# Attention stage: shift rows prepared per pair of units, pair-interleaved query buffers, one key-0 value load per batch, longer score lag

A Trainium2 kernel in raw Bass, reviewed for correctness before it was run.

## The reference

~~~python
import numpy as np
import jax
import jax.numpy as jnp
def _softmax(x, axis=-1):
    return jax.nn.softmax(x, axis=axis)
def _gelu(x):
    return jax.nn.gelu(x, approximate=True)
def _silu(x):
    return jax.nn.silu(x)
def _sigmoid(x):
    return jax.nn.sigmoid(x)
def _layernorm(x, axis=-1, eps=1e-05):
    m = jnp.mean(x, axis=axis, keepdims=True)
    v = jnp.var(x, axis=axis, keepdims=True)
    return (x - m) / jnp.sqrt(v + eps)
def _scatter_add(tgt, idx, src, axis=0):
    return tgt.at[idx].add(src)
def _segment_sum(src, seg, n):
    return jax.ops.segment_sum(src, seg, n)
kernel_name = 'mk_seq_preln_d1_jaxref_r4_96f8ed'
def setup_inputs(seed: int=0):
    np.random.seed(seed)
    _w = jnp.asarray
    def _L0_attn_setup():
        import jax, jax.numpy as jnp
        import numpy as np
        B, T, D = (2, 512, 256)
        H = 16
        HD = D // H
        WINDOW = 128
        N_GLOBAL = 1
        SCALE = 1.0 / np.sqrt(HD)
        def _attend_mask(T):
            idx = jnp.arange(T)
            dist = jnp.abs(idx[:, None] - idx[None, :])
            attend = dist <= WINDOW
            glb = idx < N_GLOBAL
            attend = attend | glb[:, None] | glb[None, :]
            return attend
        key = jax.random.key(seed)
        ks = jax.random.split(key, 5)
        scale_w = 1.0 / np.sqrt(D)
        return {'x': jax.random.normal(ks[0], (B, T, D), dtype=jnp.float32), 'Wq': jax.random.normal(ks[1], (D, D), dtype=jnp.float32) * scale_w, 'Wk': jax.random.normal(ks[2], (D, D), dtype=jnp.float32) * scale_w, 'Wv': jax.random.normal(ks[3], (D, D), dtype=jnp.float32) * scale_w, 'Wo': jax.random.normal(ks[4], (D, D), dtype=jnp.float32) * scale_w}
    _L0_attn_in = _L0_attn_setup()
    def _L0_ffn_setup():
        import jax, jax.numpy as jnp
        import numpy as np
        def _bitlinear(x, w_latent):
            scale = jax.lax.stop_gradient(jnp.clip(jnp.mean(jnp.abs(w_latent), axis=1, keepdims=True), 1e-05, None))
            tern = jnp.clip(jnp.round(w_latent / scale), -1.0, 1.0)
            w = w_latent + jax.lax.stop_gradient(tern - w_latent)
            return x @ (w * scale).T
        key = jax.random.key(seed)
        ks = jax.random.split(key, 6)
        dim, hidden, rank = (256, 1024, 16)
        B, S = (4, 1024)
        x = jax.random.normal(ks[0], (B, S, dim), dtype=jnp.float32)
        w_fc = 0.02 * jax.random.normal(ks[1], (hidden, dim), dtype=jnp.float32)
        w_proj = 0.02 * jax.random.normal(ks[2], (dim, hidden), dtype=jnp.float32)
        u = 0.02 * jax.random.normal(ks[3], (hidden, rank), dtype=jnp.float32)
        v = 0.02 * jax.random.normal(ks[4], (rank, dim), dtype=jnp.float32)
        fast_b = jax.random.normal(ks[5], (rank, rank), dtype=jnp.float32)
        gate = jnp.float32(0.05)
        return {'x': x, 'fast_b': fast_b, 'w_fc': w_fc, 'w_proj': w_proj, 'u': u, 'v': v, 'gate': gate}
    _L0_ffn_in = _L0_ffn_setup()
    _d = {'L0_attn_x': _L0_attn_in['x'], 'L0_attn_Wq': _L0_attn_in['Wq'], 'L0_attn_Wk': _L0_attn_in['Wk'], 'L0_attn_Wv': _L0_attn_in['Wv'], 'L0_attn_Wo': _L0_attn_in['Wo'], 'L0_ffn_fast_b': _L0_ffn_in['fast_b'], 'L0_ffn_w_fc': _L0_ffn_in['w_fc'], 'L0_ffn_w_proj': _L0_ffn_in['w_proj'], 'L0_ffn_u': _L0_ffn_in['u'], 'L0_ffn_v': _L0_ffn_in['v'], 'L0_ffn_gate': _L0_ffn_in['gate']}
    _x0 = _d['L0_attn_x']
    _d['L0_attn_x'] = jax.random.normal(jax.random.fold_in(jax.random.key(seed), 1), (4, 2048, 256), dtype=_x0.dtype)
    del _x0
    return _d
def reference(L0_attn_x, L0_attn_Wq, L0_attn_Wk, L0_attn_Wv, L0_attn_Wo, L0_ffn_fast_b, L0_ffn_w_fc, L0_ffn_w_proj, L0_ffn_u, L0_ffn_v, L0_ffn_gate):
    def _L0_attn_ref(x, Wq, Wk, Wv, Wo):
        import jax, jax.numpy as jnp
        import numpy as np
        B, T, D = (2, 512, 256)
        H = 16
        HD = D // H
        WINDOW = 128
        N_GLOBAL = 1
        SCALE = 1.0 / np.sqrt(HD)
        def _attend_mask(T):
            idx = jnp.arange(T)
            dist = jnp.abs(idx[:, None] - idx[None, :])
            attend = dist <= WINDOW
            glb = idx < N_GLOBAL
            attend = attend | glb[:, None] | glb[None, :]
            return attend
        Bb, Tt, Dd = x.shape
        q = (x @ Wq.T).reshape(Bb, Tt, H, HD).transpose(0, 2, 1, 3)
        k = (x @ Wk.T).reshape(Bb, Tt, H, HD).transpose(0, 2, 1, 3)
        v = (x @ Wv.T).reshape(Bb, Tt, H, HD).transpose(0, 2, 1, 3)
        attend = _attend_mask(Tt)
        logits = jnp.einsum('bhqd,bhkd->bhqk', q, k) * SCALE
        logits = jnp.where(attend[None, None, :, :], logits, -jnp.inf)
        weights = jax.nn.softmax(logits, axis=-1)
        weights = jnp.nan_to_num(weights)
        out = jnp.einsum('bhqk,bhkd->bhqd', weights, v)
        out = out.transpose(0, 2, 1, 3).reshape(Bb, Tt, Dd)
        return out @ Wo.T
    def _L0_ffn_ref(x, fast_b, w_fc, w_proj, u, v, gate):
        import jax, jax.numpy as jnp
        import numpy as np
        def _bitlinear(x, w_latent):
            scale = jax.lax.stop_gradient(jnp.clip(jnp.mean(jnp.abs(w_latent), axis=1, keepdims=True), 1e-05, None))
            tern = jnp.clip(jnp.round(w_latent / scale), -1.0, 1.0)
            w = w_latent + jax.lax.stop_gradient(tern - w_latent)
            return x @ (w * scale).T
        h = _bitlinear(x, w_fc) + gate * (x @ v.T @ fast_b.T @ u.T)
        r = jnp.maximum(h, 0.0)
        return _bitlinear(r * r, w_proj)
    x = L0_attn_x
    x = x + _L0_attn_ref(_layernorm(x, axis=-1), L0_attn_Wq, L0_attn_Wk, L0_attn_Wv, L0_attn_Wo)
    x = x + _L0_ffn_ref(_layernorm(x, axis=-1), L0_ffn_fast_b, L0_ffn_w_fc, L0_ffn_w_proj, L0_ffn_u, L0_ffn_v, L0_ffn_gate)
    return x
_drawn_inputs = setup_inputs
def setup_inputs(seed=0):
    import zlib
    import numpy as np
    out = dict(_drawn_inputs(seed))
    spreads = {}
    factors = {'L0_ffn_fast_b': 8.0, 'L0_ffn_u': 8.0, 'L0_ffn_v': 8.0}
    for name, (base, spread) in spreads.items():
        noise = np.random.default_rng([zlib.crc32(name.encode()), seed]).standard_normal(out[name].shape)
        drawn = base * np.exp(spread * noise) if base else spread * noise
        out[name] = jnp.asarray(drawn.astype(out[name].dtype))
    for name, factor in factors.items():
        out[name] = (out[name] * factor).astype(out[name].dtype)
    return out
~~~

## The kernel before

This version passed the check below.

Parts that the change does not touch are left out, as marked.

~~~python
from contextlib import ExitStack
import numpy as np
import concourse.bass as bass
from concourse import mybir
ACT = mybir.ActivationFunctionType
ALU = mybir.AluOpType
AX = mybir.AxisListType
F32 = mybir.dt.float32
F32R = mybir.dt.float32r
BF16 = mybir.dt.bfloat16
P = 128
B, T, D = 4, 2048, 256
H, HD = 16, 16
HID = 1024
RANK = 16
MH = HID // P
N = B * T
KT = D // P
GT = 512
TB = GT // P
G = N // GT
GB = T // GT
VW = HD + 1
VROW = H * VW
EPS = 1e-5
QSCALE = 1.0 / float(np.sqrt(HD))
NEG = -3.0e38
TWO_ONES = float(np.array([0x3F803F80], np.uint32).view(np.float32)[0])
DMA = 16
HIGH, MID, LOW = 0, 1, 2
PLACE = ({HIGH: 0, MID: 1, LOW: 2}, {LOW: 0, MID: 1, HIGH: 2})
PARTS = 3
SLOTS = 6
SINGLES = ((MID, HIGH, HIGH), (HIGH, MID, HIGH))
SLOT_ROWS = SLOTS * HD
SHIFT_ROWS = 3
NQ = 4
UPG = H // NQ
UNITS = G * UPG
UPB = GB * UPG
P0_BUFS = 2 * UPG
Q_BUFS = 6
PRELOADED = 2
KPITCH = P + 1
KGT = TB * KPITCH
KROW = T // P * KPITCH
SUB = 32
SUBS = GT // SUB
QUADS = P // SUB
WINDOW = 2 * P + SUB + 2
BAND_DONE = 1 + 1 + 2 * QUADS
# ... lines 52 to 69 left out
class Norm:
    def __init__(self, nc, ctx, name, outer=None, powers=0):
        self.powers = powers
        def sb(n, shape):
            return ctx.enter_context(nc.sbuf_tensor(f"{name}_{n}", shape, F32))
# ... lines 75 to 85 left out
        self.s_step, self.s_sd, self.s_back, self.s_shift, self.s_scaled, self.s_power = (
            (outer or ctx).enter_context(nc.semaphore(f"{name}_{n}")) for n in ("step", "sd", "back", "shift", "scaled", "power"))
# ... lines 88 to 198 left out
def stage_project(nc, x, attn_w, q_dram, k_dram, va_dram, o_dram, weights, sh):
    NB, QR, VS = T // P, 32, VROW + VW
    with ExitStack() as ctx:
        def sb(name, shape, dt=F32):
            return ctx.enter_context(nc.sbuf_tensor(f"p_{name}", shape, dt))
        def sem(name):
            return ctx.enter_context(nc.semaphore(f"p_{name}"))
# ... lines 206 to 237 left out
        banks = [ctx.enter_context(nc.psum_tensor(f"p_bank{i}", [P, GT], F32)) for i in range(8)]
# ... lines 239 to 259 left out
        STORES = PARTS
        MASKS = 3 * KT + 3 + 1 + B
# ... lines 262 to 264 left out
        LN, LF, LT, LP = 1, 2, 3, 4
# ... lines 266 to 473 left out
        def _(act):
# ... lines 475 to 483 left out
            def body(at):
# ... lines 485 to 495 left out
                def v(b):
                    act.wait_ge(s_v, q.g * TB + b + 1)
                    act.activation(va[:, bass.ds(q.g * TB + b, 1), :].rearrange("p a (h e) -> p (a h) e", e=VW)
                                   [:, :, 0:HD],
                                   v_bank[b % 2][:, 0:D + H].rearrange("p (h e) -> p h e", e=HD),
                                   ACT.Copy).then_inc(s_vout, 1)
                if t:
                    wait(act, s_t, (t.g - 2) * KT + KT)
# ... lines 504 to 524 left out
                if t and t.g == 0:
                    act.wait_ge(s_wlo, 1)
                    act.activation(wq_t[:].rearrange("p k n -> p (k n)"), w_bank[0][:], ACT.Copy).then_inc(s_whi, 1)
                if t:
                    wait(act, s_v, (t.g - 2) * TB + TB)
                    for k in range(KT):
                        act.wait_ge(s_t, t.g * KT + k + 1)
                        act.activation(xt_hi[:, t.par, k, :], t_bank[k][:], ACT.Copy).then_inc(s_hi, 1)
                if q:
                    mid(0)
# ... lines 535 to 559 left out
        def _(dve):
# ... lines 561 to 578 left out
            dve.wait_ge(s_x0v, 8)
            dve.tensor_scalar(x0n[:], x0[:], x0_mv[:, 0:1], x0_rs[:], ALU.subtract, ALU.mult).then_inc(s_x0v, 1)
            def w_low(w):
                dve.wait_ge(s_whi, (1, 3)[w])
# ... lines 583 to 590 left out
            def body(at):
# ... lines 592 to 595 left out
                def rest_of(u):
                    dve.wait_ge(s_high, q.g * 4 + u + 1)
                    wait(dve, s_low, (q.g - 1) * 4 + u + 1)
                    if u < KT:
                        ins = dve.scalar_tensor_tensor(out=rest[:, u, :], in0=qk_bank[u][:], scalar=QSCALE,
                                                       in1=q_parts[:, q.par, u, PLACE[0][HIGH], :],
                                                       op0=ALU.mult, op1=ALU.subtract)
                    else:
                        ins = dve.tensor_tensor(rest[:, u, :].rearrange("p (n e) -> p n e", e=P), blocks(qk_bank[u]),
                                                part_of(q, u, HIGH), ALU.subtract)
                    ins.then_inc(s_rest, 1)
                if q and q.g == 0:
                    dve.wait_ge(s_whi, 4)
                    dve.tensor_tensor(wv_lo[:, 0, :, 0:D], w_bank[2][:].rearrange("p (k n) -> p k n", k=KT),
                                      wv_hi[:, 0, :, 0:D].bitcast(F32), ALU.subtract).then_inc(s_wlo, 1)
                    dve.wait_ge(s_chi, 1)
                    dve.tensor_tensor(wv_lo[:, :, :, D:D + H],
                                      c_bank[:, 0:KT * B * H].rearrange("p (k b h) -> p b k h", k=KT, b=B),
                                      wv_hi[:, :, :, D:D + H].bitcast(F32), ALU.subtract).then_inc(s_clo, 1)
                if q:
                    rest_of(0)
# ... lines 617 to 627 left out
                if t:
                    for k in range(KT):
                        dve.wait_ge(s_hi, t.g * KT + k + 1)
                        dve.tensor_tensor(xt_lo[:, t.par, k, :], t_bank[k][:],
                                          xt_hi[:, t.par, k, :].bitcast(F32), ALU.subtract).then_inc(s_lo, 1)
                if first:
                    norm.blocks(dve, xb[:, n.ring], n, (1,))
# ... lines 635 to 642 left out
                if q and q.of_batch == 1 and q.batch:
                    dve.wait_ge(s_vout, q.batch * GB * TB)
                    token_maxima(q.batch - 1)
            for i in range(LT):
# ... lines 647 to 660 left out
            dve.tensor_tensor(q0_d[:], head_of[:].unsqueeze(2).broadcast_to([P, KT, B, H]),
                              q0[:].unsqueeze(3).broadcast_to([P, KT, B, H]), ALU.mult).then_inc(s_x0v, 1)
            w_low(1)
            dve.wait_ge(s_x[2], DMA)
# ... lines 665 to 670 left out
            dve.wait_ge(s_rpe, 1)
            dve.tensor_reduce(m_neg[:], turn_bank[0:B * H, 0:P], AX.X, ALU.max, negate=True).then_inc(s_rv, 1)
            dve.wait_ge(s_rv, 2)
            dve.tensor_scalar(m_diag[:], ident[0:B * H, 0:B * H], m_neg[:, 0:1], None, ALU.mult).then_inc(s_rv, 1)
# ... lines 675 to 683 left out
            dve.wait_ge(s_mask, MASKS)
            dve.reciprocal(rden[:], sum_bank[:, HD:VW]).then_inc(s_rv, 1)
            dve.wait_ge(s_rv, 5)
            dve.scalar_tensor_tensor(out=picked[:].rearrange("p h e -> p (h e)"), in0=sum_bank[:, 0:VROW],
# ... lines 688 to 693 left out
    def __init__(self, n):
        self.n, self.i = n, n % UPB
        self.gi, self.hq, self.batch = self.i // UPG, n % UPG, n // UPB
        self.g, self.gpar = n // UPG, n // UPG % 2
        self.p0, self.q, self.upar, self.uhalf = n % P0_BUFS, n % Q_BUFS, n % 2, n // 2
        self.ghalf = self.g // 2
def march(body, lags):
    for i in range(UNITS + lags):
        body(lambda lag, i=i: Unit(i - lag) if 0 <= i - lag < UNITS else None)
SCORE_TILES = ((0, 0, 1, 0, 3), (0, 3, 4, 3, 1),
               (1, 0, 0, 0, 2), (1, 2, 3, 2, 2),
               (2, 0, -1, 0, 1), (2, 1, 2, 1, 3))
HEAD_COLS = 3 * GT
CUT_AHEAD, CUT_BEHIND, CUT_STEP = 0, 2, 3
SUM_ORDER = (1, -1, 2, 4, 0, 3)
CHUNK_COLS = ((0, 2 * GT), (2 * GT, HEAD_COLS))
CHUNKS = 2 * NQ
TILES = SUBS
TURN_BANKS = 4
MASKED = 2 * TB * KPITCH
KEY0 = P
L_MAX, L_SHIFT, L_SCORE, L_SUM, L_OUT = 2, 3, 4, 5, 6
STORES = (3 * QUADS, 2 * QUADS)
BEFORE_TILES = (("score", 0), ("score", 1))
AFTER_TILE = (
    (), (("score", 2),), (), (), (("score", 3), ("score", 4), ("score", 5)),
    (), (), (("sum", 0),), (("score", 6), ("score", 7), ("sum", 1)),
    (), (("sum", 2),), (("score", 8), ("score", 9), ("score", 10)),
    (), (), (("sum", 3), ("score", 11), ("sum", 4)), (("sum", 5),))
def in_group(gi, kb):
    return not (gi == 0 and kb == -1) and not (gi == GB - 1 and kb == TB)
class Weights:
    WORDS = 4 * KT * HID // 2 + 2 * KT * D + HID + 2 * KT * P + 2 * D + MH
    def __init__(self, nc, outer, wo, fast_b, w_fc, w_proj, u, v, gate):
        def sem(name):
            return outer.enter_context(nc.semaphore(f"w_{name}"))
        with ExitStack() as place:
            def sb(name, shape, dt=F32R):
                return place.enter_context(nc.sbuf_tensor(f"w_{name}", shape, dt))
# ... lines 733 to 742 left out
    def begin_early(self, nc, ctx):
        self.u_in = ctx.enter_context(nc.sbuf_tensor("z_u_in", [P, MH, RANK], F32))
        self.u_div = ctx.enter_context(nc.sbuf_tensor("z_u_div", [P, MH, RANK], F32))
        self.u_hi = ctx.enter_context(nc.sbuf_tensor("z_u_hi", [P, MH, RANK], F32R))
    def begin(self, nc, ctx, ident, ones, ring):
        def sb(name, shape, dt=F32):
            return ctx.enter_context(nc.sbuf_tensor(f"z_{name}", shape, dt))
# ... lines 750 to 762 left out
    SMALL = 5
# ... lines 764 to 821 left out
    def dve_scales(self, dve, mag, half, nhalf, width, sums, start):
        dve.wait_ge(self.s_dve, start + sums)
        dve.tensor_scalar(mag[:], mag[:], 1.0 / width, 1e-5, ALU.mult, ALU.max).then_inc(self.s_dve, 1)
        dve.wait_ge(self.s_dve, start + sums + 1)
        dve.tensor_scalar(half[:], mag[:], 0.5, None, ALU.mult)
        dve.tensor_scalar(nhalf[:], mag[:], -0.5, None, ALU.mult).then_inc(self.s_dve, 1)
    DONE1, DONE2 = 7, 7 + KT + 2
    def dve_ternary(self, dve, w, half, nhalf, done, n):
# ... lines 830 to 832 left out
        elif n:
            dve.wait_ge(done, n % MH)
        dve.tensor_tensor(self.below[:], w, nhalf.broadcast_to([P, D]), ALU.is_lt).then_inc(self.s_low, 1)
        dve.wait_ge(self.s_low, n + 1)
        dve.scalar_tensor_tensor(out=w, in0=w, scalar=half, in1=self.below[:], op0=ALU.is_gt, op1=ALU.subtract
                                 ).then_inc(done, 1)
    def dve_low(self, dve):
# ... lines 840 to 853 left out
        dve.tensor_tensor(self.v_t[:, :, 0, 32:32 + RANK], self.v_low[:],
                          self.v_t[:, :, 0, 0:RANK].bitcast(F32), ALU.subtract).then_inc(self.s_lo, 1)
        dve.wait_ge(self.s_pc, 1)
        dve.tensor_tensor(self.wo_lo[:].rearrange("p k n -> p (k n)"), self.ring[0][:],
                          self.wo_hi[:].bitcast(F32).rearrange("p k n -> p (k n)"), ALU.subtract).then_inc(self.s_lo, 1)
    def pe_wo(self, pe):
        pe.wait_ge(self.s_in, self.SMALL * DMA)
# ... lines 861 to 903 left out
    def act_wo(self, act):
        act.wait_ge(self.s_pt, 1)
        act.activation(self.wo_hi[:].rearrange("p k n -> p (k n)"), self.ring[0][:], ACT.Copy).then_inc(self.s_pc, 1)
    def act_w1(self, act, n):
        k, c = n // 2, n % 2 * GT
        act.wait_ge(self.s_pt, 3 + n)
        act.activation(self.w1_t[:, k, c:c + GT], self.ring[(2 + n) % 4][:], ACT.Copy).then_inc(self.s_pc, 1)
    def act_u(self, act, n):
        act.wait_ge(self.s_pt, 7 + n)
        act.activation(self.u_t[:, n * GT:(n + 1) * GT], self.ring[2 + n][:], ACT.Copy).then_inc(self.s_pc, 1)
    def act_w2(self, act, n):
        act.wait_ge(self.s_pt, 9 + n)
        act.activation(self.w2_t[:, 2 * n:2 * n + 2, :].rearrange("p a b -> p (a b)"), self.ring[n][:], ACT.Copy
                       ).then_inc(self.s_pc, 1)
    COPIES = 12
    def act_mag(self, act):
        act.wait_ge(self.s_pt, 13)
        act.activation(self.mag_row[:], self.ring[0][:], ACT.Copy).then_inc(self.s_pc, 1)
class Shared:
    def __init__(self, nc, outer, ctx, row, band, weights_words):
        def sb(name, shape, dt=F32):
            return ctx.enter_context(nc.sbuf_tensor(f"e_{name}", shape, dt))
        def sem(name):
            return outer.enter_context(nc.semaphore(f"e_{name}"))
        self.nc, self.row, self.band = nc, row, band
        with ExitStack() as place:
            def over(name, shape, dt=F32):
                return place.enter_context(nc.sbuf_tensor(f"f_{name}", shape, dt))
# ... lines 932 to 946 left out
        k_first = sb("k0", [P, NQ * KROW // 2])
        q_all = sb("q", [P, Q_BUFS, NQ * GT // 2])
        sb("gap", [P, weights_words])
        k_all = sb("k", [P, UPG - 1, NQ * KROW // 2])
        self.kt = [k.bitcast(BF16).rearrange("p (h t) -> p h t", h=NQ)
                   for k in [k_first[:]] + [k_all[:, q] for q in range(UPG - 1)]]
        self.qw = [q_all[:, i].bitcast(BF16).rearrange("p (h t) -> p h t", h=NQ) for i in range(Q_BUFS)]
        assert (UNITS - 4) % Q_BUFS == 0 and Q_BUFS * NQ * GT // 2 == TB * D + NQ * GT // 2 + 8 * GT
        self.ident = sb("ident", [P, P])
        self.turned = sb("turned", [P, 2, SUBS, SUB])
        self.p0 = sb("p0", [P, P0_BUFS, SUBS])
        self.t0 = sb("key0_part", [P, 3, SUBS, HD])
        self.den, self.rden = sb("den", [P, 2, SUBS]), sb("rden", [P, 2, SUBS])
# ... lines 960 to 963 left out
        psum = ctx.enter_context(nc.psum_tensor("e_psum", [P, 8, GT], F32))
# ... lines 965 to 976 left out
    def keep(self, nc, ctx):
        ctx.enter_context(nc.sbuf_tensor("e_place", [P, self.words], F32))
    LOADS = 1 + len(SINGLES[0])
# ... lines 980 to 1000 left out
    def pool_band(self, pool, tri):
# ... lines 1002 to 1009 left out
        for side, col in ((0, 0), (1, WINDOW - SUB)):
            pool.wait_ge(self.s_band, 2 + side * QUADS)
            for j in range(QUADS):
                rows = slice(j * SUB, (j + 1) * SUB)
                pool.tensor_copy(band[rows, col:col + SUB], tri[rows, side, rows]).then_inc(self.s_band, 1)
    def pool_zeros(self, pool):
        for i in range(Q_BUFS):
            pool.memset(self.qw[i][SLOT_ROWS:P].bitcast(F32), 0.0).then_inc(self.s_zero, 1)
    def ones_filled(self, eng, q):
        eng.memset(self.kt[q][SLOT_ROWS:P].bitcast(F32), TWO_ONES).then_inc(self.s_ones[q], 1)
    def dve_sums_turned(self, dve, u):
        dve.wait_ge(self.s_sum, u.n + 1)
        wait(dve, self.s_den, u.n - 1)
        wait(dve, self.s_num, u.n - 1)
        dve.transpose(self.turned[:, u.upar].rearrange("p b e -> p (b e)"), self.sum_bank).then_inc(self.s_turned, 1)
    def dve_denominators(self, dve, u):
        dve.wait_ge(self.s_den, u.n + 1)
        dve.reciprocal(self.rden[:, u.upar], self.den[:, u.upar]).then_inc(self.s_rden, 1)
def stage_attend(nc, outer, block, q_dram, k_dram, va_dram, o_dram, sh, weights, feed):
    with ExitStack() as ctx:
        def sb(name, shape, dt=F32):
            return ctx.enter_context(nc.sbuf_tensor(f"a_{name}", shape, dt))
        def sem(name):
            return outer.enter_context(nc.semaphore(f"a_{name}"))
        kt, qw, ident, turned, p0, t0, den, rden, num, ob = (
            sh.kt, sh.qw, sh.ident, sh.turned, sh.p0, sh.t0, sh.den, sh.rden, sh.num, sh.ob)
        vw = sb("v", [P, 2, TB + 2, VROW])
        v0 = sb("v0", [P, UPG, VW])
        band = sh.band
        gate0 = sb("gate0", [P, SUBS])
        masked = sb("masked", [P, QUADS * MASKED - KPITCH + WINDOW])
        mx, mt = sb("max", [P, UPG, SUB]), sb("max_turned", [P, SUB])
        d0 = sb("d0", [P, 2, TILES])
        rest = sb("neg_rest", [P, SUB])
        shift = sb("shift", [P, 2, SHIFT_ROWS, SUB], BF16)
        pe_w = sb("weights", [P, 2, NQ * HEAD_COLS])
        score, sum_bank = sh.score, sh.sum_bank
        weights.move(ident, sh.banks[0:3] + [sum_bank])
        s_init, s_ident, s_gate0 = sem("init"), sem("ident"), sem("gate0")
        s_zero, s_ones, s_load = sh.s_zero, sh.s_ones, sh.s_load
        s_v, s_v0 = [sem("v_in0"), sem("v_in1")], [sem(f"v0_in{q}") for q in range(UPG)]
        s_row = [sem("row0"), sem("row1")]
        s_tile, s_mx, s_m = sem("tile"), sem("max_zero"), sem("m")
        s_tile_read, s_score, s_exp, s_sum, s_turned, s_out = (
            sh.s_tile_read, sh.s_score, sh.s_exp, sh.s_sum, sh.s_turned, sh.s_out)
        s_den, s_rden, s_num = sh.s_den, sh.s_rden, sh.s_num
        s_high, s_rest, s_mid, s_low = sem("m_high"), sem("m_rest"), sem("m_mid"), sem("m_low")
        s_d0, s_p0 = sem("d0"), sem("p0")
        s_cut = sem("cut")
        s_t0, s_gate = sem("t0"), sem("gate")
        s_o = sh.s_o
        def stored(u):
            return (u.batch * STORES[u.gpar] + (0, 0, 2 * QUADS, QUADS)[u.gi]) * DMA
        def keys_of(gi, j):
            start = (gi * TB + j // QUADS - 1) * KPITCH + 1 + j % QUADS * SUB
            return start, max(0, -start), min(WINDOW, KROW - start)
# ... lines 1066 to 1068 left out
        def masked_place(u, j):
            t, quad = divmod(j, QUADS)
            return quad * MASKED + (u.upar * TB + t) * KPITCH
        def window(gi):
            return (1 if gi == 0 else 0), (TB + 1 if gi == GB - 1 else TB + 2)
        @block.sync
        def _(sp):
            def body(at):
                if u := at(L_SHIFT):
                    if u.n < Q_BUFS:
                        sp.wait_ge(s_zero, u.n + 1)
                    for part, ready in ((HIGH, s_high), (MID, s_mid), (LOW, s_low)):
                        sp.wait_ge(ready, u.n + 1)
                        for h in range(NQ):
                            row = qw[u.q][SLOT_ROWS + part:SLOT_ROWS + part + 1, h, :]
                            sp.dma_start(row.rearrange("s (b r) -> s b r", r=SUB),
                                         shift[h * SUB:h * SUB + SUBS, u.upar, part, :]
                                         ).then_inc(s_row[u.upar], DMA)
                if (u := at(L_SHIFT)) and u.hq == 0:
                    wait(sp, s_sum, u.n - UPG)
                    lo, hi = window(u.gi)
                    sp.dma_start(vw[:, u.gpar, lo:hi, :],
                                 va_dram[bass.ds(u.g * GT + (lo - 1) * P, (hi - lo) * P), :]
                                 .rearrange("(w p) n -> p w n", p=P)).then_inc(s_v[u.gpar], DMA)
                if (u := at(L_SHIFT)) and u.gi == 0:
                    wait(sp, s_t0, u.n - UPG + 1)
                    for j in range(QUADS):
                        h = j * UPG + u.hq
                        sp.dma_start(v0[j * SUB:(j + 1) * SUB, u.hq],
                                     va_dram[bass.ds(u.batch * T, 1), h * VW:(h + 1) * VW].to_broadcast((SUB, VW))
                                     ).then_inc(s_v0[u.hq], DMA)
                if (u := at(0)) and u.n >= PRELOADED:
                    wait(sp, s_score, (u.n - Q_BUFS) * CHUNKS + CHUNKS)
                    sh.load_unit(sp, u, q_dram, k_dram)
                if (u := at(L_SHIFT)) and u.n == UNITS - 2:
                    sp.wait_ge(sh.s_row0, DMA)
                    feed.load_o(sp, Group(0))
                if (u := at(L_SHIFT)) and u.n == UNITS - 1:
                    feed.load_x(sp, Group(0))
                if (u := at(L_OUT)) and u.hq == UPG - 1 and u.n < UNITS - 1:
                    sp.wait_ge(s_o, u.n + 1)
                    for j in range(QUADS):
                        dst, src = sh.rows_of(o_dram, u.g, j), ob[j * SUB:(j + 1) * SUB, u.gpar]
                        if u.gi == 0:
                            sp.dma_start(dst[1:SUB, 0], src[1:SUB, 0]).then_inc(s_out[u.gpar], DMA)
                            dst, src = dst[:, 1:SUBS], src[:, 1:SUBS]
                        sp.dma_start(dst, src).then_inc(s_out[u.gpar], DMA)
            march(body, L_OUT)
        @block.gpsimd
        def _(pool):
            identity(pool, ident[:], s_ident)
            pool.memset(gate0[:], 1.0).then_inc(s_gate0, 1)
            pool.wait_ge(s_gate0, 1)
            pool.memset(gate0[:, 0:QUADS], 0.0).then_inc(s_gate0, 1)
            pool.wait_ge(s_gate0, 2)
            for j in range(QUADS):
                pool.memset(gate0[j * SUB:j * SUB + 1, QUADS:QUADS + 1], 0.0).then_inc(s_gate0, 1)
            pool.wait_ge(s_gate0, 2 + QUADS)
            for q in range(1, UPG):
                sh.ones_filled(pool, q)
# ... lines 1129 to 1138 left out
            def body(at):
                um, us, uo = at(L_SHIFT), at(L_SCORE), at(L_OUT)
                if uo:
                    pool.wait_ge(s_turned, uo.n + 1)
                    pool.tensor_tensor(den[:, uo.upar], turned[:, uo.upar, :, HD], p0[:, uo.p0], ALU.add
                                       ).then_inc(s_den, 1)
                    pool.tensor_tensor(num[:, uo.upar], turned[:, uo.upar, :, 0:HD], t0[:, uo.n % 3], ALU.add
                                       ).then_inc(s_num, 1)
                if us:
                    pool.wait_ge(s_p0, us.n + 1)
                    if us.gi == 0:
                        pool.tensor_tensor(p0[:, us.p0], p0[:, us.p0], gate0[:], ALU.mult).then_inc(s_gate, 1)
                        pool.wait_ge(s_gate, us.batch * UPG + us.hq + 1)
                        pool.wait_ge(s_v0[us.hq], (us.batch + 1) * QUADS * DMA)
                    wait(pool, s_num, us.n - 2)
                    pool.tensor_tensor(
                        t0[:, us.n % 3], v0[:, us.hq, 0:HD].unsqueeze(1).broadcast_to([P, SUBS, HD]),
                        p0[:, us.p0].unsqueeze(2).broadcast_to([P, SUBS, HD]), ALU.mult).then_inc(s_t0, 1)
                if um:
                    pool.wait_ge(s_mid, um.n + 1)
                    pool.tensor_tensor(shift[:, um.upar, LOW, :], rest[:], shift[:, um.upar, MID, :], ALU.subtract
                                       ).then_inc(s_low, 1)
                    pool.wait_ge(s_tile_read, um.n * TILES + TILES)
                    wait(pool, s_p0, um.n - 1)
                    pool.tensor_tensor(d0[:, um.upar].rearrange("p (t j) -> p t j", j=QUADS), key0_scores(um),
                                       mx[:, um.hq, 0:TILES].rearrange("p (t j) -> p t j", j=QUADS), ALU.subtract
                                       ).then_inc(s_d0, 1)
                if uo:
                    pool.wait_ge(s_num, uo.n + 1)
                    pool.wait_ge(s_rden, uo.n + 1)
                    if uo.hq == 0:
                        wait(pool, s_out[uo.gpar], stored(uo))
                    o = ob[:, uo.gpar, :, uo.hq * HD:(uo.hq + 1) * HD]
                    pool.tensor_tensor(o, num[:, uo.upar], rden[:, uo.upar].unsqueeze(2).broadcast_to([P, SUBS, HD]),
# ... lines 1173 to 1182 left out
        def _(pe):
            def body(at):
                ux, us, up = at(L_MAX), at(L_SCORE), at(L_SUM)
                def max_tile(j):
                    if not ux:
                        return
                    if j == 0:
                        pe.wait_ge(s_load[ux.q], sh.loaded(ux))
                    wait(pe, s_tile_read, ux.n * TILES + j + 1 - TURN_BANKS)
                    start, lo, hi = keys_of(ux.gi, j)
                    for h in range(NQ):
                        ins = pe.matmul(sh.tile_bank(j)[h * SUB:(h + 1) * SUB, lo:hi],
                                        qw[ux.q][0:SLOT_ROWS, h, j * SUB:(j + 1) * SUB],
                                        kt[ux.hq][0:SLOT_ROWS, h, start + lo:start + hi], start=True, stop=True)
                    ins.then_inc(s_tile, 1)
                def score_bank(n):
                    if not us:
                        return
                    h, third = divmod(n, 3)
                    if n == 0:
                        if us.n == 0:
                            pe.wait_ge(s_init, 3)
                        if us.n < UPG:
                            pe.wait_ge(s_ones[us.hq], 1)
                        pe.wait_ge(s_row[us.upar], (us.uhalf + 1) * DMA * SHIFT_ROWS * NQ)
                    if third == 0:
                        wait(pe, s_exp, us.n * CHUNKS + 2 * h - 1)
                    if third == 2:
                        wait(pe, s_exp, us.n * CHUNKS + 2 * h)
                    tiles = [x for x in SCORE_TILES if x[0] == third and in_group(us.gi, x[2])]
                    for _, col, kb, qb, m in tiles:
# ... lines 1214 to 1221 left out
                def sum_block(o):
# ... lines 1223 to 1225 left out
                    if o == 0:
                        pe.wait_ge(s_cut, up.n * 4 + 4)
                        wait(pe, s_turned, up.n)
                        if up.hq == 0:
                            pe.wait_ge(s_v[up.gpar], (up.ghalf + 1) * DMA)
                    if in_group(up.gi, kb):
                        third, col, _, qb, m = [x for x in SCORE_TILES if x[2] == kb][0]
# ... lines 1233 to 1270 left out
        def _(act):
            act.wait_ge(s_ident, 2)
            act.activation(kt[0][SLOT_ROWS:P].bitcast(F32).rearrange("p h t -> p (h t)"),
                           ident[SLOT_ROWS:P, 0:1].broadcast_to([P - SLOT_ROWS, NQ * KROW // 2]), ACT.Copy,
                           bias=TWO_ONES, scale=0.0).then_inc(s_ones[0], 1)
            for n in (2, 3):
                weights.act_w1(act, n)
# ... lines 1278 to 1281 left out
            def body(at):
# ... lines 1283 to 1285 left out
                for c in range(CHUNKS):
                    if us:
                        act.wait_ge(s_score, us.n * CHUNKS + c + 1)
                        if c == 0:
                            wait(act, s_sum, us.n - 1)
                        lo, hi = (c // 2 * HEAD_COLS + x for x in CHUNK_COLS[c % 2])
                        act.activation(pe_w[:, us.upar, lo:hi], score[c % 2][:], ACT.Exp).then_inc(s_exp, 1)
                    if um and c == 0:
                        act.wait_ge(s_m, um.n + 1)
                        wait(act, s_row[um.upar], um.uhalf * DMA * SHIFT_ROWS * NQ)
                        act.activation(shift[:, um.upar, HIGH, :], mt[:], ACT.Copy, scale=-1.0).then_inc(s_high, 1)
                    if um and c == 2:
                        act.wait_ge(s_rest, um.n + 1)
                        act.activation(shift[:, um.upar, MID, :], rest[:], ACT.Copy).then_inc(s_mid, 1)
                    if um and c == CHUNKS - 1:
                        act.wait_ge(s_d0, um.n + 1)
                        wait(act, s_den, um.n + 1 - P0_BUFS)
                        act.activation(p0[:, um.p0], d0[:, um.upar, :], ACT.Exp).then_inc(s_p0, 1)
                if uo and uo.n == UNITS - 2:
                    feed.act_norm_high(act, Group(0))
# ... lines 1306 to 1308 left out
                    for bank in (score[0], score[1], sum_bank):
                        act.activation(bank[:], ident[:, 0:1].broadcast_to(list(bank.shape)), ACT.Copy, scale=0.0
                                       ).then_inc(s_init, 1)
            march(body, L_OUT)
        @block.vector
        def _(dve):
            dve.memset(mx[:], 0.0).then_inc(s_mx, 1)
            dve.wait_ge(s_mx, 1)
            dve.wait_ge(sh.s_band, BAND_DONE)
            def body(at):
                ux, um, uo = at(L_MAX), at(L_SHIFT), at(L_OUT)
                if um:
                    dve.wait_ge(s_tile_read, um.n * TILES + TILES)
                    wait(dve, s_rest, um.n)
                    dve.transpose(mt[:], mx[:, um.hq, :]).then_inc(s_m, 1)
                if uo and uo.n < UNITS - 2:
                    sh.dve_sums_turned(dve, uo)
                for j in range(TILES):
                    if um and j == 4:
                        dve.wait_ge(s_high, um.n + 1)
                        wait(dve, s_low, um.n)
                        dve.scalar_tensor_tensor(out=rest[:], in0=mt[:], scalar=-1.0,
                                                 in1=shift[:, um.upar, HIGH, :], op0=ALU.mult, op1=ALU.subtract
                                                 ).then_inc(s_rest, 1)
                    if ux:
                        start, lo, hi = keys_of(ux.gi, j)
                        bank, place = sh.tile_bank(j), masked_place(ux, j)
                        if j == 0:
                            wait(dve, s_d0, ux.n - 1)
                        if j == TILES - QUADS:
                            wait(dve, s_d0, ux.n)
                        dve.wait_ge(s_tile, ux.n * TILES + j + 1)
                        dve.tensor_tensor_reduce(
                            out=masked[:, place + lo:place + hi], in0=bank[:, lo:hi],
                            in1=band[:, lo:hi], scale=1.0, scalar=NEG, op0=ALU.add, op1=ALU.max,
                            accum_out=mx[:, ux.hq, j:j + 1]).then_inc(s_tile_read, 1)
                    if um and um.n == UNITS - 1 and j == 6:
                        feed.dve_o_high(dve, Group(0))
                        feed.dve_o_low(dve, Group(0))
                    if uo and uo.n == UNITS - 3 and j == 4:
                        feed.dve_x1(dve, Group(0))
                        feed.dve_front(dve, Group(0))
                    if uo and j == 11:
# ... lines 1352 to 1362 left out
class Feed:
    def __init__(self, nc, ctx, x, o_dram, sh, weights, out):
        def sem(name):
            return ctx.enter_context(nc.semaphore(f"f_{name}"))
        self.sh, self.w = sh, weights
        self.scaled = ctx.enter_context(nc.sbuf_tensor("f_scaled", [P, 2, 2 * D], F32))
# ... lines 1369 to 1388 left out
    def load_o(self, sp, q):
        sh = self.sh
        if q.g == 0:
            sp.wait_ge(sh.s_score, (UNITS - 3) * CHUNKS)
            sp.wait_ge(sh.s_out[0], DMA * STORES[0])
            sp.wait_ge(sh.s_out[1], DMA * STORES[1])
        if q.g == 2:
            sp.wait_ge(sh.s_out[0], DMA * STORES[0] * B)
            sp.wait_ge(sh.s_out[1], DMA * (STORES[1] * B - QUADS))
        if q.g == G - 1:
            sp.wait_ge(sh.s_out[1], DMA * STORES[1] * B)
# ... lines 1400 to 1402 left out
    def load_x(self, sp, q):
        if q.g == 0:
            sp.wait_ge(self.sh.s_score, (UNITS - 2) * CHUNKS)
        wait(sp, self.s_out[q.ring], q.turn * DMA)
        sp.dma_start(self.sh.x_rows[:, q.ring], self.x_v[q.g]).then_inc(self.s_xin[q.ring], DMA)
    def store_attention(self, sp):
        sh = self.sh
        sp.wait_ge(sh.s_o, UNITS)
        for j in range(QUADS):
            sp.dma_start(sh.rows_of(self.o_dram, G - 1, j), sh.ob[j * SUB:(j + 1) * SUB, (G - 1) % 2]
# ... lines 1413 to 1421 left out
    def pe_turn_o(self, pe, q, z=None):
        pe.wait_ge(self.s_oin[q.par], (q.half + 1) * DMA)
        if q.g == 0:
            pe.wait_ge(self.sh.s_tile_read, UNITS * TILES)
        if q.g == 1:
            pe.wait_ge(self.s_x1, KT)
# ... lines 1428 to 1446 left out
    def pe_attention(self, pe, q):
        w, sh = self.w, self.sh
        pe.wait_ge(self.s_otc, q.g * KT + KT)
        if q.g == 1:
            pe.wait_ge(sh.s_exp, UNITS * CHUNKS)
        for c in range(2):
            wait(pe, self.s_x1, (q.g - 1) * 2 + c + 1)
# ... lines 1454 to 1477 left out
    def pe_output(self, pe, q, j, halves=(0, 1)):
        sh = self.sh
        pe.wait_ge(self.s_r2lo, q.g * MH + j + 1)
        if q.g == 0 and j == 0:
            pe.wait_ge(sh.s_turned, UNITS)
        for c in halves:
            if j == 0:
# ... lines 1485 to 1495 left out
    def act_o_high(self, act, q):
        for k in range(KT):
            act.wait_ge(self.s_ot, q.g * KT + k + 1)
            wait(act, self.s_a, (q.g - 1) * 2 + 2)
            act.activation(self.sh.ot_hi[:, k, :], self.t_bank[k][:], ACT.Copy).then_inc(self.s_oth, 1)
    def act_norm_high(self, act, q):
        for k in range(KT):
            act.wait_ge(self.s_xt, q.g * KT + k + 1)
            wait(act, self.s_h, (q.g - 2) * MH + MH)
            act.activation(self.sh.xt_hi[:, q.par, k, :], self.t_bank[k][:], ACT.Copy).then_inc(self.s_hi, 1)
    def act_z_high(self, act, q):
        act.wait_ge(self.s_z, q.g + 1)
        wait(act, self.s_h, q.g * MH)
        act.activation(self.sh.zs[:], self.t_bank[0][:], ACT.Copy).then_inc(self.s_zhi, 1)
    def act_squares(self, act, q, j):
        sh = self.sh
# ... lines 1512 to 1527 left out
    def dve_o_low(self, dve, q):
        for k in range(KT):
            dve.wait_ge(self.s_oth, q.g * KT + k + 1)
            dve.tensor_tensor(self.sh.ot_lo[:, k, :], self.t_bank[k][:], self.sh.ot_hi[:, k, :].bitcast(F32),
                              ALU.subtract).then_inc(self.s_otc, 1)
    def dve_x1(self, dve, q):
        dve.wait_ge(self.s_xin[q.ring], (q.turn + 1) * DMA)
# ... lines 1535 to 1579 left out
def stage_feed(block, feed):
    sh, norm = feed.sh, feed.norm
    LX, LF, LB = 1, 2, 3
# ... lines 1583 to 1688 left out
def layer(nc, x, wq, wk, wv, wo, fast_b, w_fc, w_proj, u, v, gate, out):
    q_dram = nc.dram_tensor("q_parts", [G, UPG // KT, HD, PARTS, NQ, KT, GT], BF16, kind="Internal").ap()
    k_dram = nc.dram_tensor("k_parts", [G, UPG // KT, HD, PARTS, NQ, KT, KGT], BF16, kind="Internal").ap()
    va_dram = nc.dram_tensor("v_ones", [N, VROW], F32, kind="Internal").ap()
    o_dram = nc.dram_tensor("attention", [N, D], F32, kind="Internal").ap()
    with ExitStack() as outer:
        row = outer.enter_context(nc.sbuf_tensor("row", [B, H, HD], F32))
        band = outer.enter_context(nc.sbuf_tensor("band", [P, -(-WINDOW // 16) * 16], BF16))
# ... lines 1697 to 1705 left out
_INS = ["x", "Wq", "Wk", "Wv", "Wo", "fast_b", "w_fc", "w_proj", "u", "v", "gate"]
def kernel(**inputs):
# ... lines 1708 to 1711 left out
    for name in _INS:
# ... lines 1713 to 1717 left out
        args.append(nc.dram_tensor(f"in_{name}", a.shape, mybir.dt.from_np(a.dtype), kind="ExternalInput").ap())
    out = nc.dram_tensor("out", (B, T, D), F32, kind="ExternalOutput").ap()
# ... lines 1720 to 1723 left out
~~~

## The change

The softmax shift rows are built once for two consecutive units instead of once per unit. The 16 tile maxima of each unit fill one half of a 32-column block, so one transpose, one three-way bf16 split and three DMAs serve both units. Query buffers are interleaved by head and unit, so each shift row of a pair is a single contiguous run, and the score, sum and output lags grow by one trip to leave time for the second unit of the pair. The value row of key 0 is loaded once per batch into a double buffer.

~~~diff
--- before.py
+++ after.py
@@ -696,8 +696,10 @@
         self.gi, self.hq, self.batch = self.i // UPG, n % UPG, n // UPB
         self.g, self.gpar = n // UPG, n // UPG % 2
         self.p0, self.q, self.upar, self.uhalf = n % P0_BUFS, n % Q_BUFS, n % 2, n // 2
         self.ghalf = self.g // 2
+        self.pair, self.last = n // 2, n % 2 == 1
+        self.ppar, self.phalf = self.pair % 2, self.pair // 2
 def march(body, lags):
     for i in range(UNITS + lags):
         body(lambda lag, i=i: Unit(i - lag) if 0 <= i - lag < UNITS else None)
 SCORE_TILES = ((0, 0, 1, 0, 3), (0, 3, 4, 3, 1),
@@ -711,9 +713,9 @@
 TILES = SUBS
 TURN_BANKS = 4
 MASKED = 2 * TB * KPITCH
 KEY0 = P
-L_MAX, L_SHIFT, L_SCORE, L_SUM, L_OUT = 2, 3, 4, 5, 6
+L_MAX, L_SHIFT, L_SCORE, L_SUM, L_OUT = 2, 3, 5, 6, 7
 STORES = (3 * QUADS, 2 * QUADS)
 BEFORE_TILES = (("score", 0), ("score", 1))
 AFTER_TILE = (
     (), (("score", 2),), (), (), (("score", 3), ("score", 4), ("score", 5)),
@@ -949,9 +951,11 @@
         sb("gap", [P, weights_words])
         k_all = sb("k", [P, UPG - 1, NQ * KROW // 2])
         self.kt = [k.bitcast(BF16).rearrange("p (h t) -> p h t", h=NQ)
                    for k in [k_first[:]] + [k_all[:, q] for q in range(UPG - 1)]]
-        self.qw = [q_all[:, i].bitcast(BF16).rearrange("p (h t) -> p h t", h=NQ) for i in range(Q_BUFS)]
+        self.q_pairs = [q_all[:, i:i + 2].rearrange("p e n -> p (e n)").bitcast(BF16).rearrange("p (h e t) -> p h e t", h=NQ, e=2)
+                        for i in range(0, Q_BUFS, 2)]
+        self.qw = [self.q_pairs[i // 2][:, :, i % 2] for i in range(Q_BUFS)]
         assert (UNITS - 4) % Q_BUFS == 0 and Q_BUFS * NQ * GT // 2 == TB * D + NQ * GT // 2 + 8 * GT
         self.ident = sb("ident", [P, P])
         self.turned = sb("turned", [P, 2, SUBS, SUB])
         self.p0 = sb("p0", [P, P0_BUFS, SUBS])
@@ -1013,9 +1017,9 @@
                 rows = slice(j * SUB, (j + 1) * SUB)
                 pool.tensor_copy(band[rows, col:col + SUB], tri[rows, side, rows]).then_inc(self.s_band, 1)
     def pool_zeros(self, pool):
         for i in range(Q_BUFS):
-            pool.memset(self.qw[i][SLOT_ROWS:P].bitcast(F32), 0.0).then_inc(self.s_zero, 1)
+            pool.memset(self.qw[i][SLOT_ROWS:P], 0.0).then_inc(self.s_zero, 1)
     def ones_filled(self, eng, q):
         eng.memset(self.kt[q][SLOT_ROWS:P].bitcast(F32), TWO_ONES).then_inc(self.s_ones[q], 1)
     def dve_sums_turned(self, dve, u):
         dve.wait_ge(self.s_sum, u.n + 1)
@@ -1033,24 +1037,24 @@
             return outer.enter_context(nc.semaphore(f"a_{name}"))
         kt, qw, ident, turned, p0, t0, den, rden, num, ob = (
             sh.kt, sh.qw, sh.ident, sh.turned, sh.p0, sh.t0, sh.den, sh.rden, sh.num, sh.ob)
         vw = sb("v", [P, 2, TB + 2, VROW])
-        v0 = sb("v0", [P, UPG, VW])
+        v0 = sb("v0", [P, 2, UPG * VW])
         band = sh.band
         gate0 = sb("gate0", [P, SUBS])
         masked = sb("masked", [P, QUADS * MASKED - KPITCH + WINDOW])
-        mx, mt = sb("max", [P, UPG, SUB]), sb("max_turned", [P, SUB])
+        mx, mt = sb("max", [P, 2, 2 * TILES]), sb("max_turned", [P, SUB])
         d0 = sb("d0", [P, 2, TILES])
         rest = sb("neg_rest", [P, SUB])
         shift = sb("shift", [P, 2, SHIFT_ROWS, SUB], BF16)
         pe_w = sb("weights", [P, 2, NQ * HEAD_COLS])
         score, sum_bank = sh.score, sh.sum_bank
         weights.move(ident, sh.banks[0:3] + [sum_bank])
         s_init, s_ident, s_gate0 = sem("init"), sem("ident"), sem("gate0")
         s_zero, s_ones, s_load = sh.s_zero, sh.s_ones, sh.s_load
-        s_v, s_v0 = [sem("v_in0"), sem("v_in1")], [sem(f"v0_in{q}") for q in range(UPG)]
+        s_v, s_v0 = [sem("v_in0"), sem("v_in1")], [sem("v0_in0"), sem("v0_in1")]
         s_row = [sem("row0"), sem("row1")]
-        s_tile, s_mx, s_m = sem("tile"), sem("max_zero"), sem("m")
+        s_tile, s_m = sem("tile"), sem("m")
         s_tile_read, s_score, s_exp, s_sum, s_turned, s_out = (
             sh.s_tile_read, sh.s_score, sh.s_exp, sh.s_sum, sh.s_turned, sh.s_out)
         s_den, s_rden, s_num = sh.s_den, sh.s_rden, sh.s_num
         s_high, s_rest, s_mid, s_low = sem("m_high"), sem("m_rest"), sem("m_mid"), sem("m_low")
@@ -1073,38 +1077,35 @@
             return (1 if gi == 0 else 0), (TB + 1 if gi == GB - 1 else TB + 2)
         @block.sync
         def _(sp):
             def body(at):
-                if u := at(L_SHIFT):
+                if (u := at(L_SHIFT)) and u.last:
                     if u.n < Q_BUFS:
                         sp.wait_ge(s_zero, u.n + 1)
                     for part, ready in ((HIGH, s_high), (MID, s_mid), (LOW, s_low)):
-                        sp.wait_ge(ready, u.n + 1)
-                        for h in range(NQ):
-                            row = qw[u.q][SLOT_ROWS + part:SLOT_ROWS + part + 1, h, :]
-                            sp.dma_start(row.rearrange("s (b r) -> s b r", r=SUB),
-                                         shift[h * SUB:h * SUB + SUBS, u.upar, part, :]
-                                         ).then_inc(s_row[u.upar], DMA)
+                        sp.wait_ge(ready, u.pair + 1)
+                        row = sh.q_pairs[u.q // 2][SLOT_ROWS + part:SLOT_ROWS + part + 1]
+                        sp.dma_start(row.rearrange("s h e (b r) -> s (h e b) r", r=SUB), shift[:, u.ppar, part, :]
+                                     ).then_inc(s_row[u.ppar], DMA)
                 if (u := at(L_SHIFT)) and u.hq == 0:
                     wait(sp, s_sum, u.n - UPG)
                     lo, hi = window(u.gi)
                     sp.dma_start(vw[:, u.gpar, lo:hi, :],
                                  va_dram[bass.ds(u.g * GT + (lo - 1) * P, (hi - lo) * P), :]
                                  .rearrange("(w p) n -> p w n", p=P)).then_inc(s_v[u.gpar], DMA)
-                if (u := at(L_SHIFT)) and u.gi == 0:
-                    wait(sp, s_t0, u.n - UPG + 1)
+                if (u := at(L_SHIFT)) and u.gi == 0 and u.hq == 0:
+                    wait(sp, s_t0, (u.batch - 1) * UPB)
                     for j in range(QUADS):
-                        h = j * UPG + u.hq
-                        sp.dma_start(v0[j * SUB:(j + 1) * SUB, u.hq],
-                                     va_dram[bass.ds(u.batch * T, 1), h * VW:(h + 1) * VW].to_broadcast((SUB, VW))
-                                     ).then_inc(s_v0[u.hq], DMA)
+                        sp.dma_start(v0[j * SUB:(j + 1) * SUB, u.batch % 2],
+                                     va_dram[bass.ds(u.batch * T, 1), j * UPG * VW:(j + 1) * UPG * VW]
+                                     .to_broadcast((SUB, UPG * VW))).then_inc(s_v0[u.batch % 2], DMA)
                 if (u := at(0)) and u.n >= PRELOADED:
                     wait(sp, s_score, (u.n - Q_BUFS) * CHUNKS + CHUNKS)
                     sh.load_unit(sp, u, q_dram, k_dram)
-                if (u := at(L_SHIFT)) and u.n == UNITS - 2:
+                if (u := at(L_SCORE)) and u.n == UNITS - 3:
                     sp.wait_ge(sh.s_row0, DMA)
                     feed.load_o(sp, Group(0))
-                if (u := at(L_SHIFT)) and u.n == UNITS - 1:
+                if (u := at(L_SCORE)) and u.n == UNITS - 2:
                     feed.load_x(sp, Group(0))
                 if (u := at(L_OUT)) and u.hq == UPG - 1 and u.n < UNITS - 1:
                     sp.wait_ge(s_o, u.n + 1)
                     for j in range(QUADS):
@@ -1148,21 +1149,22 @@
                     pool.wait_ge(s_p0, us.n + 1)
                     if us.gi == 0:
                         pool.tensor_tensor(p0[:, us.p0], p0[:, us.p0], gate0[:], ALU.mult).then_inc(s_gate, 1)
                         pool.wait_ge(s_gate, us.batch * UPG + us.hq + 1)
-                        pool.wait_ge(s_v0[us.hq], (us.batch + 1) * QUADS * DMA)
+                        pool.wait_ge(s_v0[us.batch % 2], (us.batch // 2 + 1) * QUADS * DMA)
                     wait(pool, s_num, us.n - 2)
                     pool.tensor_tensor(
-                        t0[:, us.n % 3], v0[:, us.hq, 0:HD].unsqueeze(1).broadcast_to([P, SUBS, HD]),
+                        t0[:, us.n % 3], v0[:, us.batch % 2, us.hq * VW:us.hq * VW + HD].unsqueeze(1).broadcast_to([P, SUBS, HD]),
                         p0[:, us.p0].unsqueeze(2).broadcast_to([P, SUBS, HD]), ALU.mult).then_inc(s_t0, 1)
+                if um and um.last:
+                    pool.wait_ge(s_mid, um.pair + 1)
+                    pool.tensor_tensor(shift[:, um.ppar, LOW, :], rest[:], shift[:, um.ppar, MID, :], ALU.subtract
+                                       ).then_inc(s_low, 1)
                 if um:
-                    pool.wait_ge(s_mid, um.n + 1)
-                    pool.tensor_tensor(shift[:, um.upar, LOW, :], rest[:], shift[:, um.upar, MID, :], ALU.subtract
-                                       ).then_inc(s_low, 1)
                     pool.wait_ge(s_tile_read, um.n * TILES + TILES)
                     wait(pool, s_p0, um.n - 1)
                     pool.tensor_tensor(d0[:, um.upar].rearrange("p (t j) -> p t j", j=QUADS), key0_scores(um),
-                                       mx[:, um.hq, 0:TILES].rearrange("p (t j) -> p t j", j=QUADS), ALU.subtract
+                                       mx[:, um.ppar, um.upar * TILES:(um.upar + 1) * TILES].rearrange("p (t j) -> p t j", j=QUADS), ALU.subtract
                                        ).then_inc(s_d0, 1)
                 if uo:
                     pool.wait_ge(s_num, uo.n + 1)
                     pool.wait_ge(s_rden, uo.n + 1)
@@ -1203,9 +1205,9 @@
                         if us.n == 0:
                             pe.wait_ge(s_init, 3)
                         if us.n < UPG:
                             pe.wait_ge(s_ones[us.hq], 1)
-                        pe.wait_ge(s_row[us.upar], (us.uhalf + 1) * DMA * SHIFT_ROWS * NQ)
+                        pe.wait_ge(s_row[us.ppar], (us.phalf + 1) * DMA * SHIFT_ROWS)
                     if third == 0:
                         wait(pe, s_exp, us.n * CHUNKS + 2 * h - 1)
                     if third == 2:
                         wait(pe, s_exp, us.n * CHUNKS + 2 * h)
@@ -1289,15 +1291,15 @@
                         if c == 0:
                             wait(act, s_sum, us.n - 1)
                         lo, hi = (c // 2 * HEAD_COLS + x for x in CHUNK_COLS[c % 2])
                         act.activation(pe_w[:, us.upar, lo:hi], score[c % 2][:], ACT.Exp).then_inc(s_exp, 1)
-                    if um and c == 0:
-                        act.wait_ge(s_m, um.n + 1)
-                        wait(act, s_row[um.upar], um.uhalf * DMA * SHIFT_ROWS * NQ)
-                        act.activation(shift[:, um.upar, HIGH, :], mt[:], ACT.Copy, scale=-1.0).then_inc(s_high, 1)
-                    if um and c == 2:
-                        act.wait_ge(s_rest, um.n + 1)
-                        act.activation(shift[:, um.upar, MID, :], rest[:], ACT.Copy).then_inc(s_mid, 1)
+                    if um and um.last and c == 0:
+                        act.wait_ge(s_m, um.pair + 1)
+                        wait(act, s_row[um.ppar], um.phalf * DMA * SHIFT_ROWS)
+                        act.activation(shift[:, um.ppar, HIGH, :], mt[:], ACT.Copy, scale=-1.0).then_inc(s_high, 1)
+                    if um and um.last and c == 2:
+                        act.wait_ge(s_rest, um.pair + 1)
+                        act.activation(shift[:, um.ppar, MID, :], rest[:], ACT.Copy).then_inc(s_mid, 1)
                     if um and c == CHUNKS - 1:
                         act.wait_ge(s_d0, um.n + 1)
                         wait(act, s_den, um.n + 1 - P0_BUFS)
                         act.activation(p0[:, um.p0], d0[:, um.upar, :], ACT.Exp).then_inc(s_p0, 1)
@@ -1311,25 +1313,23 @@
                                        ).then_inc(s_init, 1)
             march(body, L_OUT)
         @block.vector
         def _(dve):
-            dve.memset(mx[:], 0.0).then_inc(s_mx, 1)
-            dve.wait_ge(s_mx, 1)
             dve.wait_ge(sh.s_band, BAND_DONE)
             def body(at):
-                ux, um, uo = at(L_MAX), at(L_SHIFT), at(L_OUT)
-                if um:
+                ux, um, us, uo = at(L_MAX), at(L_SHIFT), at(L_SCORE), at(L_OUT)
+                if um and um.last:
                     dve.wait_ge(s_tile_read, um.n * TILES + TILES)
-                    wait(dve, s_rest, um.n)
-                    dve.transpose(mt[:], mx[:, um.hq, :]).then_inc(s_m, 1)
+                    wait(dve, s_rest, um.pair)
+                    dve.transpose(mt[:], mx[:, um.ppar, :]).then_inc(s_m, 1)
                 if uo and uo.n < UNITS - 2:
                     sh.dve_sums_turned(dve, uo)
                 for j in range(TILES):
-                    if um and j == 4:
-                        dve.wait_ge(s_high, um.n + 1)
-                        wait(dve, s_low, um.n)
+                    if um and um.last and j == 4:
+                        dve.wait_ge(s_high, um.pair + 1)
+                        wait(dve, s_low, um.pair)
                         dve.scalar_tensor_tensor(out=rest[:], in0=mt[:], scalar=-1.0,
-                                                 in1=shift[:, um.upar, HIGH, :], op0=ALU.mult, op1=ALU.subtract
+                                                 in1=shift[:, um.ppar, HIGH, :], op0=ALU.mult, op1=ALU.subtract
                                                  ).then_inc(s_rest, 1)
                     if ux:
                         start, lo, hi = keys_of(ux.gi, j)
                         bank, place = sh.tile_bank(j), masked_place(ux, j)
@@ -1340,10 +1340,10 @@
                         dve.wait_ge(s_tile, ux.n * TILES + j + 1)
                         dve.tensor_tensor_reduce(
                             out=masked[:, place + lo:place + hi], in0=bank[:, lo:hi],
                             in1=band[:, lo:hi], scale=1.0, scalar=NEG, op0=ALU.add, op1=ALU.max,
-                            accum_out=mx[:, ux.hq, j:j + 1]).then_inc(s_tile_read, 1)
-                    if um and um.n == UNITS - 1 and j == 6:
+                            accum_out=mx[:, ux.ppar, ux.upar * TILES + j:ux.upar * TILES + j + 1]).then_inc(s_tile_read, 1)
+                    if us and us.n == UNITS - 2 and j == 6:
                         feed.dve_o_high(dve, Group(0))
                         feed.dve_o_low(dve, Group(0))
                     if uo and uo.n == UNITS - 3 and j == 4:
                         feed.dve_x1(dve, Group(0))
~~~

## The check

The check is the build for the chip, then a run in the instruction-level simulator with its race detector on. The run must end, and the outputs must be finite and agree with the reference within bounds. The ways it can end:

A. it passes
B. a data race: two accesses to the same memory (SBUF, PSUM or DRAM) that nothing orders, a PSUM bank conflict among them
C. a semaphore race: a wait that different increments can meet, or an increment or clear that is not ordered with a wait and can change what the wait sees
D. deadlock or hang: instructions wait on each other for ever, whether the build finds the cycle, the simulator stops, or the run times out
E. NaN or inf turns up in an output or on the way
F. wrong values: finite, but they differ from the reference by more than the check allows
G. a read of memory that was never written or still holds another tile's data, or an access out of bounds
H. the build refuses the kernel: no space, an operand or instruction that the hardware rules do not allow, or a check of the builder such as low-precision accumulation
I. the chip stops the program with an error

## The review, before the run

**Shift-row layout.** `mx[:, ppar, upar*TILES + j]` is transposed in 32×32 blocks, as the Trainium skill's VectorE page describes. `mt` row `h*32 + e*16 + j` therefore holds 32 queries of head h, unit e. In `q_pairs` the bf16 strides are h=1024, e=512, b=32, so `(h e b)` merges to 128 runs of 32. This matches the 128 partitions of `shift`. All 32 columns of `mx` are written before the transpose, so dropping the memset exposes no unwritten read.

**Counts.** There are 64 units and 32 pairs.
- `s_row[ppar]` gains 3×16 = 48 per pair. PE waits `(phalf + 1) * DMA * SHIFT_ROWS`, and ACT waits `phalf * 48` before overwriting `shift`. Both are right.
- `s_m`, `s_high`, `s_rest`, `s_mid` and `s_low` all step once per pair, and every visible wait uses `pair`.
- `s_zero` is awaited at 2, 4 and 6, out of 6 increments.
- `s_v0[batch % 2]` gains 64 per batch; the wait is `(batch // 2 + 1) * 64`. The reload waits `s_t0 >= (batch - 1) * UPB`, which is the last reader two batches back.

**Reuse.**
- `mx` returns after four units. `wait(dve, s_d0, ux.n - 1)` covers Pool, and the `s_high` wait covers the transpose.
- `mt` is guarded by `s_rest >= pair`, and `rest` by `s_low >= pair`.
- LOW of `shift` follows `s_mid`, which follows ACT's `s_row` wait.
- The row DMA writes both units of a pair. For last unit n, SP has already waited in `load_unit`'s guard for score n-6, three trips earlier, and that covers n-7.
- `t0` keeps its two-trip distance. `p0` has 8 buffers, and its `s_den` guard is reached at trip n-1.

**Deadlock.** PE scores unit t-5 in trip t. If it is the first of its pair, its rows are issued in SP trip t-1. They depend on DVE, ACT and Pool in trip t-1, whose scores need rows from trip t-2 or earlier. With lag 4 this would be a cycle; lag 5 breaks it. SP's load in trip n waits for score n-6, which PE runs in trip n-1. DVE's wait at j=12 for the previous unit's `s_d0` needs `s_mid`, which needs DVE at j=4, so that is fine.

**Tail.** `load_o` is in SP trip 66, `load_x` in 67, the DVE `o` work in 67 and `dve_x1` in 68. All move by exactly one with the score lag.

**Strided query buffers.** A load of one unit touches columns interleaved with its partner's, but the sets are disjoint. The 0.0 memset in bf16 writes the same bytes as before. SBUF grows by 68-64 = 4 words per partition before rounding.

**Least trusted place.** The feed tensors are placed over the key and query buffers; that layout is not visible. Formerly words 0..1023 of `q_all` belonged to unit 60 alone. Now unit 61 owns words 256..511 and 768..1023 of them. On the scores, `load_o` for Group 0 still waits only `s_score >= (UNITS - 3) * CHUNKS`, meaning unit 60 has finished. If `o` rows lie over buffer 0, the DMA would race with unit 61's score matmuls.

If they lie over `k_first`, the wait is still exact, because `kt[0]` is last read by unit 60. `k_first` has 4128 words. Two `o` row tiles plus `ot_hi` and `ot_lo` would need about 4096, which fits closely. `load_x` waits for unit 61, which frees all of pair 0. The `o` work in DVE trip 67 should follow unit 61's scores, provided the hidden PE turn keeps its relative trip. Data written over buffers 2 and 3 before unit 63 ends would be a second hazard. `act_norm_high` comes after ACT's last exp, so it is safe.

The visible logic is consistent. The overlay is the suspicion that no shown line closes.

Chances: A 53%, B 31%, C 2%, D 4%, E 1%, F 3%, G 2%, H 4%, I 0%.

Forecast: A.

## The result

The version passed the check. It also gave the right result on a Trainium2 chip.

## Which parts matter

Each of these was run through the same check:

- the change without its part at lines 1050 to 1086 (from `s_v, s_v0 = [sem("v_in0"), sem("v_in1")], [sem(f"v0_in{q}") for q in r`) of the kernel before: failed with a semaphore race ("SemaphoreRace: PE (I-6574) waits for semaphore $230 a_row0 >= 48, which can be met by SP (I-3333) (incremented it to 16), SP (I-3334) (incremented it to 32), SP (I-3335) (incremented it to 48) and also by SP (I-3339) (incremented it to 96), SP (I-3340) (incremented it to 112), SP (I-3341) (incremented it to 128): on hardware the wait may pass after either.")
- the change without its part at lines 1093 to 1160 (from `if (u := at(L_SHIFT)) and u.gi == 0:`) of the kernel before: was refused by the build ("AssertionError: in_.size() = 544, out.size() = 2176 in_.shape = (32, 17), out.shape = (32, 68) /   line 1078, in stage_attend: @block.sync /   line 1118, in _: march(body, L_OUT)")

## Why

The arithmetic below is counted from the code. Of the change, only the full version and the two partial versions were run.

**Row semaphores.** SP now issues one DMA per part for a pair, three in all, each adding 16 to `s_row[u.ppar]`. PE waits for `(us.phalf + 1) * DMA * SHIFT_ROWS`, that is 48 per pair of the same parity. ACT waits for `um.phalf * DMA * SHIFT_ROWS` before it rewrites `shift`.

The ACT wait also keeps the semaphore unambiguous. Rows of pair p+2 are issued only after `sp.wait_ge(ready, u.pair + 1)` on `s_high`, and ACT raises `s_high` only after all 48 of pair p have arrived. A later pair's increments therefore cannot meet PE's wait for pair p.

The first partial run shows what a mismatch does. With the old SP part, twelve DMAs per unit fed the semaphore while PE still waited for 48. The detector reported that the wait "can be met by" increments to 16, 32 and 48 and also by those to 96, 112 and 128.

**Trip order.** Take a first unit n. Its partner n+1 has its shift work in trip n+4, and PE scores n in trip n+5. In ACT's loop the exp under `if us:` stands above `if um and um.last and c == 0`.

In trip n+4 that exp belongs to unit n-1, whose rows SP issued in trip n+2, so ACT reaches the HIGH copy. With `L_SCORE` left at 4, the exp above would belong to unit n. It would wait for PE's score of n, PE would wait for n's rows, and SP would wait for the HIGH copy below that exp. That would be a cycle (not run).

**Maxima and transpose.** Two units fill all 32 columns of `mx[:, ppar]`, so the removed memset left nothing unwritten. The transpose waits for `um.n * TILES + TILES` at the last unit, which covers both halves. The columns return after four units. By then DVE has passed its `s_high` wait, which follows `s_m` of that transpose, and `wait(dve, s_d0, ux.n - 1)` covers Pool's read.

**Layout.** After the transpose, the partition index is head × 32 + unit × 16 + block. `"s h e (b r) -> s (h e b) r"` on the pair buffer walks the same order, because head, unit and block step 1024, 512 and 32 elements. The old head-then-token buffer of each unit would not have merged this way. Swapping `h` and `e` in the row pattern alone would not merge either, because the steps would then run 512, 1024 and 32 (not run).

**Query buffer reuse.** The row DMA writes both units' rows. Before it, SP passed `wait(sp, s_score, (u.n - Q_BUFS) * CHUNKS + CHUNKS)` for the last unit, so units n-6 and n-7 are scored.

**Key-0 values.** Each batch adds 4 × 16 = 64 to `s_v0[batch % 2]`. The reload waits for `(u.batch - 1) * UPB` on `s_t0`, when every reader two batches back is done. The second partial run kept the old load and was refused by the build with sizes 544 against 2176. It shows that the load and the new `v0` shape belong together, and nothing about ordering.

**Tail.** `load_o` moves from trip 65 to 66, `load_x` from 66 to 67, and DVE's `o` work from 66 to 67, one trip each like the scores.

**Not settled.** The feed tensors placed over the key and query buffers are in lines left out. The full run passed with the race detector on, so it reported no conflict there, and printed lines such as the `s_score` wait in `load_o` show some of the order, but without the layout they do not show whether it suffices. The effect on speed is not shown either.

## On a chip

The kernel also gave the right result on a Trainium2 chip, but that run does not show every order in which the three row DMAs in flight on one semaphore can complete. The Trainium skill's page "DMA: Bandwidth & Descriptors" says that partial counts do not tell which bytes have landed. By the code, PE waits for the full 48 of the pair, so no completion order should matter.

## The review in hindsight

The forecast was right. The deciding steps were the count "`s_row[ppar]` gains 3×16 = 48 per pair" and the trip argument "With lag 4 this would be a cycle; lag 5 breaks it". Both hold when counted again, and the first partial run shows that the number 48 does not fit the twelve-DMA form.

Two steps were thinner than they look. For `s_row` the review matched totals and concluded "Both are right". It did not show why increments of a later pair cannot meet an earlier wait. The chain from ACT's `wait(act, s_row[um.ppar], ...)` through `s_high` to SP answers that. The first partial run raised a related fault, there among the twelve DMAs of one unit, since its highest reported count is 128 of 192. The lag argument named the engines but not the order in ACT's loop, exp above HIGH copy, which closes the cycle described under Why.

The overlay of feed tensors on the query buffers drew 31% for B. Those lines are left out, so the doubt was fair and was stated as open. The run did not bear it out.

## What to carry to other kernels

When several small DMAs are merged into fewer, recount every wait on their semaphore. Then show separately that the next round's increments cannot start before this round's have all arrived, because equal totals alone do not rule out a semaphore race. When a producer starts serving two units at once, count the trip in which the later unit is ready against the trip in which the earlier one is consumed. A buffer's new shape must change together with every load and every reader of it.
